# A change to a kernel

A Trainium2 kernel in Tile. Each change is traced through the code before it is run; then its result is given, and at the end why.

## The kernel

This version passes the check below. Parts that the changes do not touch are left out, as marked.

~~~python
from contextlib import ExitStack
import concourse.bass as bass
import concourse.tile as tile
from concourse import mybir
from concourse.masks import make_identity
from concourse._compat import with_exitstack
F32 = mybir.dt.float32
U32 = mybir.dt.uint32
I32 = mybir.dt.int32
U8 = mybir.dt.uint8
AF = mybir.ActivationFunctionType
ALU = mybir.AluOpType
AX = mybir.AxisListType
PSUM = bass.MemoryType.PSUM
DRAM = bass.MemoryType.DRAM
P = 128
EPS = 1e-5
GROUPS = 32
TAPS = 4
RATE = 0.999
class Queue:
    def __init__(self, tc, engine):
        self.tc, self.engine = tc, engine
# ... lines 24 to 53 left out
):
    nc = tc.nc
    B, C, L = x.shape
    CB = C // P
    DI = in_wT.shape[1] // 2
    DB = DI // P
    R = dt_wT.shape[0]
    N = a_log.shape[2]
    K = m.shape[0]
    KB = K // P
    T = 256
    NCH = L // T
    NG = 4
    G = N // NG
    HT = T // P
    LEAD = 3
    TT = 512
    NT = L // TT
    SUB = TT // P
    const = ctx.enter_context(tc.tile_pool(name="const", bufs=1))
    dram = ctx.enter_context(tc.tile_pool(name="dram", bufs=1, space=DRAM))
    ident = const.tile([P, P], F32, name="ident")
    make_identity(nc, ident)
    meanc = const.tile([P, P], F32, name="meanc")
    nc.gpsimd.memset(meanc, 1.0 / C)
    GS = C // GROUPS
# ... lines 80 to 84 left out
        pattern=[[-GS, P // GS], [0, GS]], channel_multiplier=1,
    )
    nc.gpsimd.affine_select(
        out=g3, in_=g3, compare_op=ALU.is_ge, fill=0.0, base=GS - 1,
        pattern=[[GS, P // GS], [0, GS]], channel_multiplier=-1,
    )
    one = const.tile([P, 1], F32, name="one")
    nc.gpsimd.memset(one, 1.0)
    epsc = const.tile([P, 1], F32, name="epsc")
    nc.gpsimd.memset(epsc, EPS)
    serb = const.tile([P, 1], F32, name="serb")
# ... lines 96 to 101 stand in the diff
    def rsqrt(nc, dst, var, work):
        nc.scalar.activation(dst, var, AF.Ln, bias=epsc)
        nc.scalar.activation(dst, dst, AF.Exp, scale=-0.5)
        nc.vector.tensor_mul(work, dst, dst)
        nc.vector.scalar_tensor_tensor(work, var, EPS, work, ALU.add, ALU.mult)
        nc.vector.tensor_scalar(work, work, -0.5, 1.5, ALU.mult, ALU.add)
        nc.vector.tensor_mul(dst, dst, work)
    def group_stats(nc, st, mu, rs, pool, psum):
        mv = pool.tile([P, CB, 2], F32, tag="gs_mv", name="gs_mv")
        for cb in range(CB):
            nc.vector.bn_aggr(mv[:, cb, :], st[:, cb].rearrange("p n s -> p (n s)"))
        w = pool.tile([P, CB, 2], F32, tag="gs_w", name="gs_w")
        pm = psum.tile([P, 2, T], F32, tag="mm", name="gs_pm")
# ... lines 115 to 121 left out
        pv = psum.tile([P, 2, T], F32, tag="mm", name="gs_pv")
        nc.tensor.matmul(pv[:, 0, :CB], gmat, d, start=True, stop=True)
        d2 = pool.tile([P, CB], F32, tag="gs_d2", name="gs_d2")
        rsqrt(nc, rs, pv[:, 0, :CB], d2)
    nc.scalar.preload_act_table_set("natural_log_exp_and_others")
    with ExitStack() as l0:
        nc = InOrder(tc, tc.nc)
        wp = l0.enter_context(tc.tile_pool(name="w0", bufs=1))
# ... lines 130 to 135 stand in the diff
        s1 = l0.enter_context(tc.tile_pool(name="s1", bufs=1))
        psa = l0.enter_context(tc.tile_pool(name="psa", bufs=2, space=PSUM))
# ... lines 138 to 146 stand in the diff
        def stats_load(b, cb, q):
            xl = t2.tile([P, 1, TT], F32, tag="xo", name="xl")
            nc.sync.dma_start(xl[:, 0], xv[b, :, cb, q * TT : (q + 1) * TT])
            return xl
        def stats_take(cb, q, xl):
            nc.vector.bn_stats(st0[:, cb, q, :], xl[:, 0])
        def stats_end(b):
            group_stats(nc, st0, gmu[0][b], grs[0][b], s1, ps)
# ... lines 155 to 200 stand in the diff
            for cb in range(CB):
                nc.tensor.matmul(
# ... lines 203 to 212 stand in the diff
        nc.vector.tensor_reduce(cws, cw, AX.X, ALU.add)
        nc.vector.tensor_mul(cws[:, :, 0], cws[:, :, 0], beta[:, :DB])
        nc.vector.tensor_add(cbias, cbias, cws[:, :, 0])
        carry = wp.tile([P, DB, N], F32, name="carry")
        halo = wp.tile([P, DB, TAPS - 1], F32, name="halo")
        chunks = [(b, c) for b in range(B) for c in range(NCH)]
        last = len(chunks) - 1
        U = DB * G
        PR = DB // 2
        state = [{} for _ in chunks]
        sts = {}
        def norms(i):
            b, c = chunks[i]
            s = state[i]
            def load_x():
                s["x"] = t2.tile([P, CB, T], F32, tag="x", name="x")
                nc.sync.dma_start(s["x"], xv[b, :, :, c * T : (c + 1) * T])
            def gn(cbs):
                d = s["x"]
                for cb in cbs:
                    nc.scalar.activation(
                        d[:, cb], d[:, cb], AF.Identity,
                        bias=gsh[b][:, cb : cb + 1], scale=grs[0][b][:, cb : cb + 1],
                    )
            def mean():
                s["pm"] = ps.tile([P, 2, T], F32, tag="mm", name="pm")
                for cb in range(CB):
                    nc.tensor.matmul(
                        s["pm"][:, 0], meanc, s["x"][:, cb], start=cb == 0, stop=cb == CB - 1
                    )
# ... lines 243 to 261 stand in the diff
                s["rs"] = s1.tile([P, 1, T], F32, tag="rs", name="rs")
                rs = s["rs"][:, 0]
# ... lines 264 to 283 stand in the diff
            pz = ps.tile([P, 2, T], F32, tag="mm", name="pz")
            for j in range(2):
                for cb in range(CB):
                    nc.tensor.matmul(
                        pz[:, j], win[:, cb, (j0 + j) * P : (j0 + j + 1) * P], d[:, cb],
                        start=cb == 0, stop=cb == CB - 1,
                    )
            return pz
        def silus(*tiles):
# ... lines 293 to 304 stand in the diff
                xi = t2.tile([P, 2, T + TAPS - 1], F32, tag="xi", name="xi")
                s["xi", p] = xi
                src = halo[:, pair]
                if c == 0:
                    src = nbeta[:, pair].to_broadcast([P, 2, TAPS - 1])
                nc.scalar.copy(xi[:, :, TAPS - 1 :], s.pop(("pz", p)))
                nc.gpsimd.tensor_copy(xi[:, :, : TAPS - 1], src)
                nc.gpsimd.tensor_copy(halo[:, pair], xi[:, :, T:])
            def u_conv(p):
                xi = s.pop(("xi", p))
                cv = ps.tile([P, 2, T], F32, tag="mm", name="cv")
                s["cv", p] = cv
                for j in range(2):
                    for k in range(TAPS):
                        nc.tensor.matmul(
# ... lines 320 to 337 stand in the diff
                xd = s1.tile([XO + 2 * N, T], F32, tag="xd", name="xd")
                s["xd"] = xd
                nc.scalar.activation(
                    xd, s.pop("px")[: XO + 2 * N, 0], AF.Identity, bias=e32
                )
                s["bcd"] = drc.tile([2 * N, T], F32, tag="bcd", name="bcd")
                nc.sync.dma_start(s["bcd"], xd[XO:])
                s["B"], s["C"] = [], []
            def spread(key, pool, off, g):
                t = pool.tile([P, NG, T], F32, tag="bc", name=f"{key}{g}")
                nc.sync.dma_start(
                    t, s["bcd"][off + g * NG : off + (g + 1) * NG].partition_broadcast(P)
# ... lines 350 to 356 stand in the diff
                        s["pd", p][:, j], wdt[:, db * P : (db + 1) * P], s["xd"][: R + 1],
# ... lines 358 to 364 stand in the diff
                nc.scalar.activation(s["delta", p], s.pop(("pd", p)), AF.Relu)
            def d_exp(p):
                e = s["e", p]
                nc.scalar.activation(e, e, AF.Exp, scale=-1.0)
                s["q", p] = s1.tile([P, 2, T], F32, tag="q", name="q")
# ... lines 370 to 376 stand in the diff
                s["lg", p] = lg
                nc.scalar.activation(lg, s.pop(("e", p)), AF.Ln, bias=one)
            def d_min(p):
                q = s["q", p]
                nc.vector.scalar_tensor_tensor(
                    q, s.pop(("lg", p)), 1.25 * 2.0**-23, q, ALU.add, ALU.min
                )
            def d_sum(p):
                d = s["delta", p]
                nc.gpsimd.tensor_add(d, d, s.pop(("q", p)))
                if c > 0:
                    if p == 0:
                        s["a0"] = t2.tile([P, DB, N], F32, tag="a0", name="a0")
                    nc.gpsimd.tensor_mul(
                        s["a0"][:, 2 * p : 2 * p + 2], A[:, 2 * p : 2 * p + 2],
                        d[:, :, 0:1].to_broadcast([P, 2, N]),
                    )
            def d_first(p):
                if c > 0:
# ... lines 396 to 405 stand in the diff
                    nc.scalar.activation(
# ... lines 407 to 429 stand in the diff
                    (29 + g, lambda g=g: spread("C", bC, N, g)),
                ]
            return parts
        def back(i):
            b, c = chunks[i]
            s = state[i]
            def load_x(cp):
                s["xo", cp] = t2.tile([P, 2, T], F32, tag="xo", name="xo")
                nc.sync.dma_start(
                    s["xo", cp], xv[b, :, 2 * cp : 2 * cp + 2, c * T : (c + 1) * T]
                )
            def mm(cb):
                if cb % 2 == 0:
                    s["po", cb // 2] = ps.tile([P, 2, T], F32, tag="mm", name="po")
                for db in range(DB):
                    nc.tensor.matmul(
                        s["po", cb // 2][:, cb % 2], wout[:, db, cb * P : (cb + 1) * P],
                        s["z"][:, db], start=db == 0, stop=db == DB - 1,
                    )
            def add(cp):
                xo = s.pop(("xo", cp))
                nc.vector.tensor_add(xo, xo, s.pop(("po", cp)))
                if c == 0 and cp == 0:
                    sts[b] = s1.tile([P, CB, NCH, 6], F32, tag="st1", name=f"st1_{b}")
                for j in range(2):
                    nc.vector.bn_stats(sts[b][:, 2 * cp + j, c, :], xo[:, j])
                nc.sync.dma_start(x1d[b][:, 2 * cp : 2 * cp + 2, c * T : (c + 1) * T], xo)
            def end():
                if c == NCH - 1:
                    group_stats(nc, sts[b], gmu[1][b], grs[1][b], s1, ps)
# ... lines 460 to 471 stand in the diff
            mine = pieces[(c - 1) * n : c * n] if c > 0 and b + 1 < B else []
            parts = []
            for k, (cb, q) in enumerate(mine):
                def take(cb=cb, q=q, box=[]):
# ... lines 476 to 509 stand in the diff
                    dA[:, n], state[i]["delta", db // 2][:, db % 2], AF.Exp,
                    scale=A[:, db, m : m + 1],
                )
            dAs[k] = dA
# ... lines 514 to 542 stand in the diff
                    )
        def turn(i, p):
            ys = s1.tile([P, HT, 2, P], F32, tag="ys", name="ys")
            nc.scalar.copy(ys, pys[i, p])
            py = psy.tile([P, 2, T], F32, tag="py", name="py")
# ... lines 548 to 555 left out
            pys[i, p] = py
        def gate(i, p):
            z = state[i]["z"][:, 2 * p : 2 * p + 2]
            nc.vector.tensor_mul(z, pys.pop((i, p)), z)
# ... lines 560 to 608 stand in the diff
    nc = tc.nc
    exd = [[dram.tile([P, KB, TT], F32, name=f"exd{b}_{t}") for t in range(NT)] for b in range(B)]
    l1 = ctx.enter_context(tc.tile_pool(name="l1", bufs=1))
    mrow = l1.tile([P, KB, C], F32, name="mrow")
    nc.sync.dma_start(mrow, m.rearrange("(kb p) c -> p kb c", p=P))
    mn = l1.tile([P, CB, K], F32, name="mn")
# ... lines 615 to 621 stand in the diff
    def inv_norm(dst, ss, work):
        nc.vector.tensor_scalar_max(ss, ss, 1e-24)
        nc.scalar.activation(dst, ss, AF.Ln)
        nc.scalar.activation(dst, dst, AF.Exp, scale=-0.5)
# ... lines 626 to 629 left out
    with ExitStack() as s:
        p1 = s.enter_context(tc.tile_pool(name="p1", bufs=1))
        p2 = s.enter_context(tc.tile_pool(name="p2", bufs=2))
        ps_t = s.enter_context(tc.tile_pool(name="ps_t", bufs=1, space=PSUM))
        ps_s = s.enter_context(tc.tile_pool(name="ps_s", bufs=2, space=PSUM))
        ps_x = s.enter_context(tc.tile_pool(name="ps_x", bufs=1, space=PSUM))
        ps_e = s.enter_context(tc.tile_pool(name="ps_e", bufs=2, space=PSUM))
        for kh in range(KH):
# ... lines 638 to 641 left out
            for cb in range(CB):
                nc.tensor.matmul(pn, ones, sq[:, cb], start=cb == 0, stop=cb == CB - 1)
            ss = p2.tile([P, TT], F32, tag="sc", name="ssm")
            nc.vector.tensor_copy(ss, pn)
            r = p2.tile([P, 1, TT], F32, tag="ex", name="rm")
# ... lines 647 to 659 stand in the diff
            nc.sync.dma_start(xf, x1d[b][:, :, t * TT : (t + 1) * TT])
            for cb in range(CB):
                nc.vector.tensor_scalar(
# ... lines 663 to 665 left out
            xT = p2.tile([P, SUB, C], F32, tag="xT", name="xT")
# ... lines 667 to 670 left out
            pt = ps_t.tile([P, C], F32, tag="pt", name="pt")
# ... lines 672 to 683 left out
        def exT_part(ex, exT, i, kh):
            px = ps_x.tile([P, KBH, P], F32, tag="px", name="px")
            for q in range(KBH):
                kb = kh * KBH + q
                nc.tensor.transpose(px[:, q], ex[:, kb * P : (kb + 1) * P], ident)
# ... lines 689 to 701 stand in the diff
        r_next = lengths(nxt)
        behind = None
        late = None
        def transpose_late(kh):
            if late is not None:
                ex, exT, i, k = late
                exT_part(ex, exT, i, kh)
                if kh == KH - 1 and i == SUB - 1:
                    b, t = tiles[k]
                    nc.sync.dma_start(exd[b][t], exT)
        for k in range(len(tiles)):
            cur, r = nxt, r_next
# ... lines 714 to 720 stand in the diff
                for kh in range(KH):
                    cols = slice(kh * TT, (kh + 1) * TT)
                    for cb in range(CB):
                        nc.tensor.matmul(
# ... lines 725 to 731 stand in the diff
                den = p2.tile([P, 1], F32, tag="den", name="den")
                nc.scalar.activation(ex, pc, AF.Exp, scale=r[:, i : i + 1], accum_out=den)
                nc.vector.reciprocal(den, den)
                nc.vector.tensor_scalar_mul(ex, ex, den)
                mx = p2.tile([P, 8], F32, tag="mx", name="mx")
                nc.vector.max(mx, sc)
                ix = p2.tile([P, 8], U32, tag="ix", name="ix")
# ... lines 739 to 791 stand in the diff
    from concourse.bass_utils import run_bass_kernel_spmd
    v = {k[3:] if k[0] == "L" else k: np.asarray(a) for k, a in inputs.items()}
    def blocks(a):
        return np.swapaxes(a.reshape(-1, P, *a.shape[1:]), 0, 1)
# ... lines 796 to 827 left out
~~~

## The check

Each version is built for the chip and then run in the instruction-level simulator with its race detector on. The run must end, and the outputs must be finite and agree with the reference within bounds. A version can fail by a data race, a semaphore race, a deadlock, NaN or inf, wrong values, a read of memory that it has not written, or a refusal by the build. The simulator fills memory that was never written with NaN and refuses most reads of bytes that still belong to an earlier tile. Tile gives a tile its slot at its first write; tiles of one tag take their slots in the order in which the code first writes them, while other ready work may be reordered; a deadlock over slots is found when the kernel is built. The race detector takes semaphore waits and drains, with what follows from them, as order. Queue order serves between TensorE's matmuls and transposes, except in the row-tile case below; on another engine it does not order a compute instruction's write after an earlier compute instruction's read, whatever the distance. It also counts as data races, when nothing orders them, two engines on one PSUM bank and 32-partition quadrant, reads included; two matmuls from different row tiles of one tiling mode into one bank and quadrant; and two Pool instructions in which different Q7 cores both read or both write the same 16 partitions, the cores being counted from each operand's start partition. A wait on an engine's compute instruction covers its earlier compute instructions. Most reads of SBUF or PSUM bytes last written under another tensor's name are refused, padding included.

## Change 1, to the kernel above

~~~diff
--- before.py
+++ after.py
@@ -96,6 +96,8 @@
     nc.gpsimd.memset(serb, -0.75 * 3.0**-0.5)
     gmu = [[const.tile([P, CB], F32, name=f"gmu{i}_{b}") for b in range(B)] for i in range(2)]
     grs = [[const.tile([P, CB], F32, name=f"grs{i}_{b}") for b in range(B)] for i in range(2)]
+    ROW = C + 16
+    tabs = [dram.tile([K, ROW], F32, name=f"tab{i}") for i in range(2)]
     x1d = [dram.tile([P, CB, L], F32, name=f"x1d{b}") for b in range(B)]
     xv = x.rearrange("b (cb p) t -> b p cb t", p=P)
     ov = out.rearrange("b (cb p) t -> b p cb t", p=P)
@@ -130,6 +132,7 @@
         bB = l0.enter_context(tc.tile_pool(name="bB", bufs=G))
         bC = l0.enter_context(tc.tile_pool(name="bC", bufs=G))
         ub = l0.enter_context(tc.tile_pool(name="ub", bufs=2))
+        uh = l0.enter_context(tc.tile_pool(name="uh", bufs=4))
         t2 = l0.enter_context(tc.tile_pool(name="t2", bufs=2))
         fed = l0.enter_context(tc.tile_pool(name="fed", bufs=LEAD))
         dl = l0.enter_context(tc.tile_pool(name="dl", bufs=DB // 2))
@@ -138,9 +141,9 @@
         psy = l0.enter_context(tc.tile_pool(name="psy", bufs=1, space=PSUM))
         ps = l0.enter_context(tc.tile_pool(name="ps", bufs=2, space=PSUM))
         drc = l0.enter_context(tc.tile_pool(name="drc", bufs=2, space=DRAM))
-        def load(shape, src, name, pool=wp):
-            t = pool.tile(shape, F32, name=name)
-            nc.sync.dma_start(t, src)
+        def load(shape, src, name, queue=nc.sync):
+            t = wp.tile(shape, F32, name=name)
+            queue.dma_start(t, src)
             return t
         gsh = [wp.tile([P, CB], F32, name=f"gsh{b}") for b in range(B)]
         st0 = s1.tile([P, CB, L // TT, 6], F32, name="st0")
@@ -155,46 +158,44 @@
             nc.vector.tensor_mul(gsh[b], gmu[0][b], grs[0][b])
             nc.vector.tensor_scalar_mul(gsh[b], gsh[b], -1.0)
         pieces = [(cb, q) for cb in range(CB) for q in range(L // TT)]
-        for cb, q in pieces:
-            stats_take(cb, q, stats_load(0, cb, q))
-        stats_end(0)
         lnw = load([P, CB], ln_w, "lnw")
         lnb = load([P, CB], ln_b, "lnb")
+        cw = load([P, DB, TAPS], conv_w, "cw")
+        cbias = load([P, DB], conv_b, "cbias")
         win = wp.tile([P, CB, 2 * DI], F32, name="win")
         for h in range(2):
             nc.sync.dma_start(
                 win[:, :, h * DI : (h + 1) * DI],
                 in_wT[:, h * DI : (h + 1) * DI].rearrange("(cb p) j -> p cb j", p=P),
             )
-        cw = load([P, DB, TAPS], conv_w, "cw")
-        cbias = load([P, DB], conv_b, "cbias")
         XO = 64
         wxp = wp.tile([P, DB, XO + 2 * N], F32, name="wxp")
         nc.gpsimd.memset(wxp[:, :, R:XO], 0.0)
         xpv = xp_wT.rearrange("(db p) j -> p db j", p=P)
-        nc.sync.dma_start(wxp[:, :, :R], xpv[:, :, :R])
-        nc.sync.dma_start(wxp[:, :, XO:], xpv[:, :, R:])
+        nc.scalar.dma_start(wxp[:, :, :R], xpv[:, :, :R])
+        nc.scalar.dma_start(wxp[:, :, XO:], xpv[:, :, R:])
         e32 = wp.tile([XO + 2 * N, 1], F32, name="e32")
         nc.gpsimd.memset(e32, 0.0)
         nc.gpsimd.memset(e32[R : R + 1], 1.0)
         wdt = wp.tile([R + 1, DI], F32, name="wdt")
-        nc.sync.dma_start(wdt[:R], dt_wT)
-        nc.sync.dma_start(
+        nc.scalar.dma_start(wdt[:R], dt_wT)
+        nc.scalar.dma_start(
             wdt[R : R + 1].rearrange("o (db p) -> o db p", p=P), dt_b.rearrange("p db -> db p")
         )
-        A = load([P, DB, N], a_log, "A")
+        A = load([P, DB, N], a_log, "A", nc.scalar)
         nc.scalar.activation(A, A, AF.Exp)
         nc.scalar.mul(A, A, -1.0)
         BIG = 1e25
         nc.vector.tensor_scalar_min(A, A, -1e-22)
-        dsk = load([P, DB], d_skip, "dsk")
-        wout = load([P, DB, C], out_wT.rearrange("(db p) c -> p db c", p=P), "wout")
-        cd = wp.tile([P, DB, TAPS, P], F32, name="cd")
-        dD = wp.tile([P, DB, P], F32, name="dD")
-        for db in range(DB):
-            for k in range(TAPS):
-                nc.vector.tensor_scalar_mul(cd[:, db, k], ident, cw[:, db, k : k + 1])
-            nc.gpsimd.tensor_scalar_mul(dD[:, db], ident, dsk[:, db : db + 1])
+        dsk = load([P, DB], d_skip, "dsk", nc.scalar)
+        big = []
+        for k in range(CB * L // (NG * T)):
+            cb, q = k // (L // (NG * T)), k % (L // (NG * T))
+            xl = (bB, bC)[k % 2].tile([P, NG, T], F32, tag="bc", name="xl0")
+            nc.sync.dma_start(
+                xl.rearrange("p n t -> p (n t)"), xv[0, :, cb, q * NG * T : (q + 1) * NG * T]
+            )
+            big.append((cb, q, xl))
         JB = 2 * DB
         pb = ps.tile([P, 2, T], F32, tag="mm", name="pb")
         for j in range(JB):
@@ -203,10 +204,23 @@
                     pb[:, 0, j : j + 1], win[:, cb, j * P : (j + 1) * P], lnb[:, cb : cb + 1],
                     start=cb == 0, stop=cb == CB - 1,
                 )
+        for cb in range(CB):
+            nc.scalar.mul(win[:, cb], win[:, cb], lnw[:, cb : cb + 1])
+        cd = wp.tile([P, DB, TAPS, P], F32, name="cd")
+        dD = wp.tile([P, DB, P], F32, name="dD")
+        for db in range(DB):
+            for k in range(TAPS):
+                nc.gpsimd.tensor_scalar_mul(cd[:, db, k], ident, cw[:, db, k : k + 1])
+            nc.gpsimd.tensor_scalar_mul(dD[:, db], ident, dsk[:, db : db + 1])
+        for cb, q, xl in big:
+            flat = xl.rearrange("p n t -> p (n t)")
+            for h in range(NG * T // TT):
+                nc.vector.bn_stats(
+                    st0[:, cb, q * NG * T // TT + h, :], flat[:, h * TT : (h + 1) * TT]
+                )
+        stats_end(0)
         beta = wp.tile([P, JB], F32, name="beta")
         nc.vector.tensor_copy(beta, pb[:, 0, :JB])
-        for cb in range(CB):
-            nc.scalar.mul(win[:, cb], win[:, cb], lnw[:, cb : cb + 1])
         nbeta = wp.tile([P, DB, 1], F32, name="nbeta")
         nc.vector.tensor_scalar_mul(nbeta[:, :, 0], beta[:, :DB], -1.0)
         cws = wp.tile([P, DB, 1], F32, name="cws")
@@ -243,19 +257,17 @@
             def centre():
                 d = s["x"]
                 nc.vector.tensor_sub(d, d, s.pop("pm")[:, 0:1, :].to_broadcast([P, CB, T]))
-            def square():
-                s["sq"] = []
-                for h in range(CB // 2):
-                    sq = t2.tile([P, 2, T], F32, tag="e", name="sq")
-                    nc.scalar.activation(sq, s["x"][:, 2 * h : 2 * h + 2], AF.Square)
-                    s["sq"].append(sq)
-            def var():
-                s["pv"] = ps.tile([P, 2, T], F32, tag="mm", name="pv")
+            def square(q):
+                s["sq"] = s1.tile([P, 2, T], F32, tag="sq", name="sq")
+                nc.scalar.activation(s["sq"], s["x"][:, 2 * q : 2 * q + 2], AF.Square)
+            def var(q):
+                if q == 0:
+                    s["pv"] = ps.tile([P, 2, T], F32, tag="mm", name="pv")
                 sq = s.pop("sq")
-                for cb in range(CB):
+                for j in range(2):
                     nc.tensor.matmul(
-                        s["pv"][:, 0], meanc, sq[cb // 2][:, cb % 2],
-                        start=cb == 0, stop=cb == CB - 1,
+                        s["pv"][:, 0], meanc, sq[:, j],
+                        start=q == 0 and j == 0, stop=2 * q + j == CB - 1,
                     )
             def root():
                 s["ve"] = s1.tile([P, T], F32, tag="ve", name="ve")
@@ -264,20 +276,22 @@
                 nc.scalar.activation(s["ve"], s.pop("pv")[:, 0], AF.Identity, bias=epsc)
                 nc.scalar.activation(rs, s["ve"], AF.Ln)
                 nc.scalar.activation(rs, rs, AF.Exp, scale=-0.5)
+            engine = nc.vector if i == 0 else nc.gpsimd
             def newton():
                 ve, rs = s.pop("ve"), s["rs"][:, 0]
-                nc.gpsimd.tensor_mul(ve, ve, rs)
-                nc.gpsimd.tensor_mul(ve, ve, rs)
-                nc.gpsimd.tensor_scalar(ve, ve, -0.5, 1.5, ALU.mult, ALU.add)
-                nc.gpsimd.tensor_mul(rs, rs, ve)
+                engine.tensor_mul(ve, ve, rs)
+                engine.tensor_mul(ve, ve, rs)
+                engine.tensor_scalar(ve, ve, -0.5, 1.5, ALU.mult, ALU.add)
+                engine.tensor_mul(rs, rs, ve)
             def scale():
                 d = s["x"]
-                nc.gpsimd.tensor_mul(d, d, s.pop("rs").to_broadcast([P, CB, T]))
+                engine.tensor_mul(d, d, s.pop("rs").to_broadcast([P, CB, T]))
             h = CB // 2
             return [
-                (4, load_x), (8, lambda: gn(range(h))), (9, lambda: gn(range(h, CB))),
-                (10, mean), (13, centre), (15, square), (16, var), (17, root), (18, newton),
-                (19, scale),
+                (-6, load_x), (1, lambda: gn(range(h))), (3, lambda: gn(range(h, CB))),
+                (9, mean), (11, centre), (14, lambda: square(0)), (15, lambda: var(0)),
+                (16, lambda: square(1)), (17, lambda: var(1)), (18, root), (19, newton),
+                (20, scale),
             ]
         def in_proj(i, j0):
             d = state[i]["x"]
@@ -293,12 +307,12 @@
             for t in tiles:
                 nc.scalar.activation(t, t, AF.Silu)
             nc.scalar.preload_act_table_set("natural_log_exp_and_others")
+        def u_of(i, db):
+            return state[i]["u", 2 * db // DB][:, db % (DB // 2)]
         def front(i):
             b, c = chunks[i]
             s = state[i]
             def u_mm(p):
-                if p == 0:
-                    s["u"] = ub.tile([P, DB, T], F32, tag="u", name="u")
                 s["pz", p] = in_proj(i, 2 * p)
             def u_xi(p):
                 pair = slice(2 * p, 2 * p + 2)
@@ -320,18 +334,21 @@
                             cv[:, j], cd[:, 2 * p + j, k], xi[:, j, k : k + T],
                             start=k == 0, stop=k == TAPS - 1,
                         )
-            def u_out(p):
+            def u_out(p, func=AF.Identity):
+                if p % 2 == 0:
+                    s["u", p // 2] = uh.tile([P, DB // 2, T], F32, tag="u", name="u")
                 cv = s.pop(("cv", p))
                 for j in range(2):
                     db = 2 * p + j
                     nc.scalar.activation(
-                        s["u"][:, db], cv[:, j], AF.Identity, bias=cbias[:, db : db + 1]
-                    )
-            def x_mm():
-                s["px"] = ps.tile([P, 2, T], F32, tag="mm", name="px")
-                for db in range(DB):
+                        u_of(i, db), cv[:, j], func, bias=cbias[:, db : db + 1]
+                    )
+            def x_mm(dbs=range(DB)):
+                if dbs[0] == 0:
+                    s["px"] = ps.tile([P, 2, T], F32, tag="mm", name="px")
+                for db in dbs:
                     nc.tensor.matmul(
-                        s["px"][: XO + 2 * N, 0], wxp[:, db], s["u"][:, db],
+                        s["px"][: XO + 2 * N, 0], wxp[:, db], u_of(i, db),
                         start=db == 0, stop=db == DB - 1,
                     )
             def x_out():
@@ -350,7 +367,7 @@
                 )
                 s[key].append(t)
             def d_mm(p):
-                s["pd", p] = ps.tile([P, 2, T], F32, tag="mm", name="pd")
+                s["pd", p] = psy.tile([P, 2, T], F32, tag="py", name="pd")
                 for j in range(2):
                     db = 2 * p + j
                     nc.tensor.matmul(
@@ -358,7 +375,7 @@
                         start=True, stop=True,
                     )
             def d_abs(p):
-                e = t2.tile([P, 2, T], F32, tag="e", name="e")
+                e = s1.tile([P, 2, T], F32, tag="e", name="e")
                 s["e", p] = e
                 s["delta", p] = dl.tile([P, 2, T], F32, tag="delta", name="delta")
                 nc.scalar.activation(e, s["pd", p], AF.Abs)
@@ -370,7 +387,7 @@
                 nc.scalar.activation(s["q", p], e, AF.Square, bias=serb, scale=3.0**-0.5)
             def d_series(p):
                 q = s["q", p]
-                nc.gpsimd.tensor_scalar(q, q, 0.8125, 1.0, ALU.add, ALU.mult)
+                nc.gpsimd.tensor_scalar(q, q, 1.0, 0.8125, ALU.mult, ALU.add)
                 nc.gpsimd.tensor_mul(q, q, s["e", p])
             def d_log(p):
                 lg = psy.tile([P, 2, T], F32, tag="py", name="lg")
@@ -396,10 +413,10 @@
                     a0 = s["a0"][:, 2 * p : 2 * p + 2]
                     nc.scalar.activation(a0, a0, AF.Exp)
             def z_mm(p):
+                s["pz", DB + p] = in_proj(i, DB + 2 * p)
+            def z_out(p):
                 if p == 0:
                     s["z"] = ub.tile([P, DB, T], F32, tag="z", name="z")
-                s["pz", DB + p] = in_proj(i, DB + 2 * p)
-            def z_out(p):
                 pz = s.pop(("pz", DB + p))
                 for j in range(2):
                     db = 2 * p + j
@@ -407,23 +424,38 @@
                         s["z"][:, db], pz[:, j], AF.Identity,
                         bias=beta[:, DB + db : DB + db + 1],
                     )
+            if i == 0:
+                return (
+                    u_mm, u_xi, u_conv, u_out, x_mm, x_out, spread, z_mm, z_out,
+                    [
+                        [
+                            lambda p=p, fn=fn: fn(p)
+                            for fn in (d_mm, d_abs, d_exp, d_series, d_log, d_min, d_sum)
+                        ]
+                        for p in range(PR)
+                    ],
+                )
+            u_at, xi_at, c_at, o_at = [-9, -7, -3, 1], [-7, -6, -1, 2], [-5, -1, 3, 5], [-2, 0, 4, 7]
+            x_at = 11
+            if i == 1:
+                u_at, xi_at, c_at, o_at = [2, 3, 6, 8], [3, 4, 7, 9], [5, 7, 9, 10], [6, 8, 10, 11]
+                x_at = 13
+            z_at = [17, 19, 20, 22]
             parts = []
             for p in range(PR):
                 parts += [
-                    (2 * p, lambda p=p: u_mm(p)), (2 * p + 1, lambda p=p: u_xi(p)),
-                    (2 * p + 3, lambda p=p: u_conv(p)), (2 * p + 4, lambda p=p: u_out(p)),
-                    (16 + 2 * p, lambda p=p: z_mm(p)), (17 + 2 * p, lambda p=p: z_out(p)),
+                    (u_at[p], lambda p=p: u_mm(p)), (xi_at[p], lambda p=p: u_xi(p)),
+                    (c_at[p], lambda p=p: u_conv(p)), (o_at[p], lambda p=p: u_out(p)),
+                    (z_at[p], lambda p=p: z_mm(p)), (z_at[p] + 1, lambda p=p: z_out(p)),
                 ]
-            parts += [(12, x_mm), (13, x_out)]
-            for p in range(PR):
-                k = 17 + 8 * p
-                d = 1 if p == 3 else 0
+                k = 19 + 8 * p
                 parts += [
                     (k, lambda p=p: d_mm(p)), (k + 1, lambda p=p: d_abs(p)),
-                    (k + 2 + d, lambda p=p: d_exp(p)), (k + 3 + d, lambda p=p: d_series(p)),
-                    (k + 4 + d, lambda p=p: d_log(p)), (k + 5 + d, lambda p=p: d_min(p)),
-                    (k + 6 + d, lambda p=p: d_sum(p)), (k + 7 + d, lambda p=p: d_first(p)),
+                    (k + 2, lambda p=p: d_exp(p)), (k + 3, lambda p=p: d_series(p)),
+                    (k + 3, lambda p=p: d_log(p)), (k + 4, lambda p=p: d_min(p)),
+                    (k + 5, lambda p=p: d_sum(p)), (k + 6, lambda p=p: d_first(p)),
                 ]
+            parts += [(x_at, x_mm), (x_at + 1, x_out)]
             for g in range(G):
                 parts += [
                     (26 + g, lambda g=g: spread("B", bB, 0, g)),
@@ -460,12 +492,12 @@
                 state[i].clear()
             parts = []
             for cp in range(CB // 2):
-                k = 10 + 3 * cp
+                k, k1, k2 = [(7, 8, 10), (12, 14, 16)][cp]
                 parts += [
-                    (6 + 3 * cp, lambda cp=cp: load_x(cp)), (k, lambda cp=cp: mm(2 * cp)),
-                    (k + 1, lambda cp=cp: mm(2 * cp + 1)), (k + 3, lambda cp=cp: add(cp)),
+                    (k - 2, lambda cp=cp: load_x(cp)), (k, lambda cp=cp: mm(2 * cp)),
+                    (k1, lambda cp=cp: mm(2 * cp + 1)), (k2, lambda cp=cp: add(cp)),
                 ]
-            return parts + [(17, end)]
+            return parts + [(21, end)]
         def stats_parts(i):
             b, c = chunks[i]
             n = 6
@@ -476,34 +508,42 @@
                     stats_take(cb, q, box.pop())
                 def fetch(cb=cb, q=q, box=take.__defaults__[2]):
                     box.append(stats_load(b + 1, cb, q))
-                parts += [(18 + 2 * k, fetch), (20 + 2 * k, take)]
+                parts += [(19 + 2 * k, fetch), (21 + 2 * k, take)]
             if mine and mine[-1] == pieces[-1]:
                 parts.append((31, lambda: stats_end(b + 1)))
             return parts
         units = [(i, db, g) for i in range(len(chunks)) for db in range(DB) for g in range(G)]
-        bus, dAs, pys = {}, {}, {}
+        bus, dAs, hcs, pys = {}, {}, {}, {}
+        def start(i, db):
+            c = chunks[i][1]
+            s = state[i]
+            du = t2.tile([P, 1, T], F32, tag="du", name="du")
+            s["du", db] = du
+            d = s["delta", db // 2][:, db % 2]
+            nc.gpsimd.tensor_mul(du[:, 0], d, u_of(i, db))
+            nc.gpsimd.memset(d[:, 0:1], BIG)
+            if c > 0:
+                s["inj", db] = t2.tile([P, N], F32, tag="inj", name="inj")
+                nc.gpsimd.tensor_mul(s["inj", db], s["a0"][:, db], carry[:, db])
         def feed(k):
             i, db, g = units[k]
             c = chunks[i][1]
             s = state[i]
-            if g == 0:
-                s["du"] = t2.tile([P, 1, T], F32, tag="du", name="du")
-                d = s["delta", db // 2][:, db % 2]
-                nc.gpsimd.tensor_mul(s["du"][:, 0], d, s["u"][:, db])
-                nc.gpsimd.memset(d[:, 0:1], BIG)
-                if c > 0:
-                    s["inj"] = t2.tile([P, N], F32, tag="inj", name="inj")
-                    nc.gpsimd.tensor_mul(s["inj"], s["a0"][:, db], carry[:, db])
             bu = fed.tile([P, NG, T], F32, tag="bu", name="bu")
-            nc.gpsimd.tensor_mul(bu, s["B"][g], s["du"].to_broadcast([P, NG, T]))
+            nc.gpsimd.tensor_mul(bu, s["B"][g], s["du", db].to_broadcast([P, NG, T]))
             if c > 0:
                 nc.gpsimd.tensor_add(
-                    bu[:, :, 0], bu[:, :, 0], s["inj"][:, g * NG : (g + 1) * NG]
+                    bu[:, :, 0], bu[:, :, 0], s["inj", db][:, g * NG : (g + 1) * NG]
                 )
             bus[k] = bu
+        def aside(k):
+            return k % U == 10
         def decay(k):
             i, db, g = units[k]
-            dA = psa.tile([P, NG, T], F32, tag="dA", name="dA")
+            if aside(k):
+                dA = s1.tile([P, NG, T], F32, tag="dS", name="dS")
+            else:
+                dA = psa.tile([P, NG, T], F32, tag="dA", name="dA")
             for n in range(NG):
                 m = g * NG + n
                 nc.scalar.activation(
@@ -514,29 +554,35 @@
         def scan(k):
             i, db, g = units[k]
             b, c = chunks[i]
-            dA, bu = dAs.pop(k), bus.pop(k)
+            dA, bu = dAs[k], bus.pop(k)
             h = dA.rearrange("p n t -> p (n t)")
             nc.vector.tensor_tensor_scan(
                 h, h, bu.rearrange("p n t -> p (n t)"), 0.0, ALU.mult, ALU.add
             )
-            hc = t2.tile([P, NG, T], F32, tag="hc", name="hc")
-            nc.vector.tensor_mul(hc, dA, state[i]["C"][g])
+            if not aside(k):
+                weigh(k, nc.vector)
             if c < NCH - 1:
                 nc.scalar.copy(carry[:, db, g * NG : (g + 1) * NG], dA[:, :, T - 1])
             if db % 2 == 0 and g == 0:
                 pys[i, db // 2] = psy.tile([P, HT, 2, P], F32, tag="yT", name="yT")
-            yT = pys[i, db // 2]
             if g == 0:
                 for hf in range(HT):
                     nc.tensor.matmul(
-                        yT[:, hf, db % 2], state[i]["u"][:, db, hf * P : (hf + 1) * P], dD[:, db],
-                        start=db % 2 == 0 and hf == 0, stop=False,
+                        pys[i, db // 2][:, hf, db % 2], u_of(i, db)[:, hf * P : (hf + 1) * P],
+                        dD[:, db], start=db % 2 == 0 and hf == 0, stop=False,
                         skip_group_check=True,
                     )
+        def weigh(k, engine):
+            i, db, g = units[k]
+            hcs[k] = t2.tile([P, NG, T], F32, tag="hc", name="hc")
+            engine.tensor_mul(hcs[k], dAs.pop(k), state[i]["C"][g])
+        def gather(k):
+            i, db, g = units[k]
+            hc = hcs.pop(k)
             for n in range(NG):
                 for hf in range(HT):
                     nc.tensor.matmul(
-                        yT[:, hf, db % 2], hc[:, n, hf * P : (hf + 1) * P], ident,
+                        pys[i, db // 2][:, hf, db % 2], hc[:, n, hf * P : (hf + 1) * P], ident,
                         is_transpose=True, start=False,
                         stop=db % 2 == 1 and g == G - 1 and n == NG - 1 and hf == HT - 1,
                         skip_group_check=True,
@@ -560,49 +606,95 @@
         def all_of(parts):
             for _, fn in sorted(parts, key=lambda e: e[0]):
                 fn()
-        all_of(norms(0))
-        late = front(0)
-        all_of([e for e in late if e[0] < 12])
-        silus(state[0]["u"])
-        all_of([e for e in late if 12 <= e[0] < U])
-        all_of(norms(1))
+        n0, n1 = ([fn for _, fn in norms(i)] for i in range(2))
+        n0.pop(0)()
+        n1.pop(0)()
+        wout = load([P, DB, C], out_wT.rearrange("(db p) c -> p db c", p=P), "wout")
+        zrow = t2.tile([P, NG, T], F32, tag="hc", name="zrow")
+        nc.gpsimd.memset(zrow, 0.0)
+        for tab in tabs:
+            for kb in range(KB):
+                nc.sync.dma_start(
+                    tab[kb * P : (kb + 1) * P],
+                    zrow.rearrange("p n t -> p (n t)")[:, :ROW],
+                )
+        for fn in n0:
+            fn()
+        u_mm, u_xi, u_conv, u_out, x_mm, x_out, spread, z_mm, z_out, dl0 = front(0)
+        nc.scalar.preload_act_table_set("silu_and_others")
+        for step in (
+            lambda: u_mm(0), lambda: u_xi(0), lambda: u_mm(1), lambda: u_conv(0),
+            lambda: u_xi(1), lambda: u_out(0, AF.Silu), lambda: u_mm(2), lambda: u_conv(1),
+            lambda: u_xi(2), lambda: u_out(1, AF.Silu), lambda: u_mm(3), lambda: u_conv(2),
+            lambda: u_xi(3), lambda: u_out(2, AF.Silu), lambda: u_conv(3),
+            lambda: x_mm(range(DB - 2)), n1[0], n1[1], lambda: u_out(3, AF.Silu),
+            lambda: x_mm(range(DB - 2, DB)),
+        ):
+            step()
+        nc.scalar.preload_act_table_set("natural_log_exp_and_others")
+        x_out()
+        for g in range(G):
+            spread("B", bB, 0, g)
+            spread("C", bC, N, g)
+        for fn in dl0[0]:
+            fn()
+        start(0, 0)
         for k in range(LEAD):
             feed(k)
         decay(0)
-        table = []
+        start(0, 1)
+        for step in (
+            dl0[1][0], n1[2], n1[3], dl0[1][1], n1[4], n1[5], dl0[1][2], lambda: z_mm(0), n1[6],
+            n1[7], dl0[1][3], dl0[1][4], n1[8], n1[9], lambda: z_out(0), lambda: z_mm(1), n1[10],
+            lambda: z_out(1),
+        ):
+            step()
+        table = [
+            (0, 0, lambda: z_mm(2)), (1, 0, lambda: z_out(2)),
+            (1, 0, lambda: z_mm(3)), (2, 0, lambda: z_out(3)),
+            (1, 0, dl0[1][5]), (1, 0, dl0[1][6]),
+        ]
+        table += [(n, 0, fn) for n, fn in zip((2, 3, 4, 5, 5, 6, 7), dl0[2])]
+        table += [(n, 0, fn) for n, fn in zip((6, 7, 14, 15, 15, 16, 17), dl0[3])]
+        for i in range(len(chunks)):
+            at = i * U
+            if i < last:
+                table += [(at + n, 1, fn) for n, fn in front(i + 1)]
+            def activate(i=i):
+                u = [state[i + 1]["u", h] for h in range(2)] if i < last else []
+                silus(state[i]["z"], *u)
+            table.append((at + (8 if i > 0 else 11), 2, activate))
+            if i + 1 < last:
+                table += [(max(at + n, 0), 3, fn) for n, fn in norms(i + 2)]
+            if i > 0:
+                table += [(at + n, 4, fn) for n, fn in back(i - 1)]
+            table += [(at + n, 5, fn) for n, fn in stats_parts(i)]
+        table.sort(key=lambda e: e[:2])
+        n_units = len(units)
         for k, (i, db, g) in enumerate(units):
             w = k % U
-            if w == 0:
-                table = [(n - U, fn) for n, fn in late if n >= U]
-                if i < last:
-                    late = front(i + 1)
-                    table += [e for e in late if e[0] < U]
-                    table.append(
-                        (11, lambda i=i: silus(state[i + 1]["u"], state[i]["z"]))
-                    )
-                else:
-                    late = []
-                    table.append((11, lambda i=i: silus(state[i]["z"])))
-                if i + 1 < last:
-                    table += norms(i + 2)
-                if i > 0:
-                    table += back(i - 1)
-                table += stats_parts(i)
-                table.sort(key=lambda e: e[0])
-            if k + 1 < len(units):
+            if k + 1 < n_units and not aside(k + 1):
                 decay(k + 1)
             if w % (2 * G) == 0 and k > 0:
                 turn(*((i, w // (2 * G) - 1) if w else (i - 1, PR - 1)))
-            if w % (2 * G) == 4 and k > 4:
-                gate(*((i, w // (2 * G) - 1) if w > 4 else (i - 1, PR - 1)))
-            while table and table[0][0] <= w:
-                table.pop(0)[1]()
+            late_gate = i == 0 and w // (2 * G) == 1
+            if w % (2 * G) == (6 if late_gate else 2) and k > 2:
+                gate(*((i, w // (2 * G) - 1) if w > 2 else (i - 1, PR - 1)))
+            while table and table[0][0] <= k:
+                table.pop(0)[2]()
+            if k + 4 < n_units and aside(k + 4):
+                decay(k + 4)
             scan(k)
-            if k + LEAD < len(units):
+            if k > 0 and aside(k - 1):
+                weigh(k - 1, nc.gpsimd)
+            for n in (k, k - 1):
+                if n in hcs:
+                    gather(n)
+            if k + LEAD < n_units:
                 feed(k + LEAD)
-            if w == U - 1:
-                while table:
-                    table.pop(0)[1]()
+            if (k + 5) % G == 0 and 2 * G <= k + 5 < n_units:
+                start(*units[k + 5][:2])
+        assert not table and not hcs
         turn(last, PR - 1)
         gate(last, PR - 1)
         all_of(back(last))
@@ -615,7 +707,7 @@
     nc.sync.dma_start(mn, mT.rearrange("(cb p) k -> p cb k", p=P))
     ones = l1.tile([P, P], F32, name="ones")
     nc.gpsimd.memset(ones, 1.0)
-    esum = l1.tile([P, KB, C], F32, name="esum")
+    p3 = ctx.enter_context(tc.tile_pool(name="q3", bufs=2))
     KH = K // TT
     KBH = KB // KH
     tiles = [(b, t) for b in range(B) for t in range(NT)]
@@ -647,13 +739,8 @@
             wk = p1.tile([P, TT], F32, tag="wk", name="wkm")
             inv_norm(r[:, 0], ss, wk)
             nc.vector.tensor_mul(mn[:, :, cols], mn[:, :, cols], r.to_broadcast([P, CB, TT]))
-        iota_i = p1.tile([P, K], I32, name="iota_i")
-        nc.gpsimd.iota(iota_i, pattern=[[1, K]], base=0, channel_multiplier=0)
-        iota = p1.tile([P, K], F32, name="iota")
-        nc.vector.tensor_copy(iota, iota_i)
-        hits = p1.tile([P, K], F32, name="hits")
-        nc.gpsimd.memset(hits, 0.0)
-        nc.gpsimd.memset(esum, 0.0)
+        for kb in range(KB):
+            nc.gpsimd.tensor_scalar(mrow[:, kb], mrow[:, kb], RATE, 0.0, ALU.mult, ALU.add)
         def load_xf(k):
             b, t = tiles[k]
             xf = p2.tile([P, CB, TT], F32, tag="xf", name="xf")
@@ -689,13 +776,26 @@
             nc.scalar.copy(
                 exT[:, kh * KBH : (kh + 1) * KBH, i * P : (i + 1) * P], px
             )
-        def esum_part(oh, xT, kb):
+        def match(s, xT, i, fx, ix):
+            dg = p2.tile([P, P], F32, tag="dg", name="dg")
+            nc.scalar.mul(dg, ident, fx)
+            pr = ps_e.tile([P, TT], F32, tag="pe", name="pr")
+            nc.tensor.matmul(pr[:, :P], ones, dg, start=True, stop=True)
+            sel = p2.tile([P, P], F32, tag="sel", name="sel")
+            nc.vector.tensor_scalar(sel, pr[:, :P], fx, None, ALU.is_equal)
+            return sel
+        def add_rows(s, xT, i, fx, ix, sel):
+            tab = tabs[s % 2]
+            at = bass.IndirectOffsetOnAxis(ap=ix[:, 0:1], axis=0)
+            rows = p2.tile([P, ROW], F32, tag="rows", name="rows")
+            nc.gpsimd.indirect_dma_start(rows, None, tab, at)
             pe = ps_e.tile([P, C], F32, tag="pe", name="pe")
-            for i in range(SUB):
-                nc.tensor.matmul(
-                    pe, oh[:, i, kb * P : (kb + 1) * P], xT[:, i], start=i == 0, stop=i == SUB - 1
-                )
-            nc.vector.tensor_add(esum[:, kb], esum[:, kb], pe)
+            nc.tensor.matmul(pe, sel, xT[:, i], start=True, stop=True)
+            cnt = p2.tile([P, 1], F32, tag="cnt", name="cnt")
+            nc.vector.tensor_reduce(cnt, sel, AX.X, ALU.add)
+            nc.vector.tensor_add(rows[:, :C], rows[:, :C], pe)
+            nc.vector.tensor_add(rows[:, C : C + 1], rows[:, C : C + 1], cnt)
+            nc.gpsimd.indirect_dma_start(tab, at, rows, None)
         nxt = load_xf(0)
         for i in range(SUB):
             turn(nxt, i)
@@ -714,7 +814,6 @@
             xf, xT, _ = cur
             if k + 1 < len(tiles):
                 nxt = load_xf(k + 1)
-            oh = p2.tile([P, SUB, K], F32, tag="oh", name="oh")
             exT = p2.tile([P, KB, TT], F32, tag="exT", name="exT")
             for i in range(SUB):
                 pc = ps_s.tile([P, K], F32, tag="pc", name="pc")
@@ -725,7 +824,11 @@
                             pc[:, cols], xf[:, cb, i * P : (i + 1) * P], mn[:, cb, cols],
                             start=cb == 0, stop=cb == CB - 1,
                         )
+                    if kh == KH - 1 and behind is not None:
+                        sel = match(*behind)
                     transpose_late(kh)
+                if behind is not None:
+                    add_rows(*behind, sel)
                 sc = p2.tile([P, K], F32, tag="sc", name="sc")
                 nc.scalar.copy(sc, pc)
                 ex = p2.tile([P, K], F32, tag="ex", name="ex")
@@ -739,53 +842,62 @@
                 nc.vector.max_index(ix, mx, sc)
                 fx = p2.tile([P, 1], F32, tag="fx", name="fx")
                 nc.vector.tensor_copy(fx, ix[:, 0:1])
-                nc.vector.tensor_scalar(oh[:, i], iota, fx, None, ALU.is_equal)
-                nc.gpsimd.tensor_add(hits, hits, oh[:, i])
+                behind = k * SUB + i, xT, i, fx, ix
                 late = ex, exT, i, k
                 if k + 1 < len(tiles):
                     turn(nxt, i)
-                if behind is not None:
-                    for kb in range(i * KB // SUB, (i + 1) * KB // SUB):
-                        esum_part(*behind, kb)
             if k + 1 < len(tiles):
                 r_next = lengths(nxt)
-            behind = oh, xT
+        add_rows(*behind, match(*behind))
         for kh in range(KH):
             transpose_late(kh)
-        for kb in range(KB):
-            esum_part(*behind, kb)
-        pk = ps_t.tile([P, C], F32, tag="pt", name="pk")
-        for kb in range(KB):
-            nc.tensor.matmul(
-                pk[:, kb : kb + 1], hits[:, kb * P : (kb + 1) * P], one, start=True, stop=True
+    with ExitStack() as s:
+        pr3 = s.enter_context(tc.tile_pool(name="r3", bufs=2))
+        ps_o = s.enter_context(tc.tile_pool(name="qo", bufs=8, space=PSUM))
+        def new_m(kb):
+            e = []
+            for i, tab in enumerate(tabs):
+                e.append(pr3.tile([P, ROW], F32, tag=f"e{i}", name=f"e{i}"))
+                nc.sync.dma_start(e[i], tab[kb * P : (kb + 1) * P])
+            nc.vector.tensor_add(e[0][:, : C + 1], e[0][:, : C + 1], e[1][:, : C + 1])
+            rc = pr3.tile([P, 1], F32, tag="rc", name="rc")
+            nc.vector.tensor_scalar(rc, e[0][:, C : C + 1], 1.0, 1e-6, ALU.mult, ALU.add)
+            nc.vector.reciprocal(rc, rc)
+            nc.vector.tensor_scalar(
+                e[0][:, :C], e[0][:, :C], rc, 1.0 - RATE, ALU.mult, ALU.mult
             )
-        rc = p1.tile([P, KB], F32, name="rc")
-        nc.vector.tensor_scalar_add(rc, pk[:, :KB], 1e-6)
-        nc.vector.reciprocal(rc, rc)
-        for kb in range(KB):
-            nc.scalar.mul(mrow[:, kb], mrow[:, kb], RATE)
-            nc.vector.tensor_scalar(
-                esum[:, kb], esum[:, kb], rc[:, kb : kb + 1], 1.0 - RATE, ALU.mult, ALU.mult
-            )
-            nc.vector.tensor_add(mrow[:, kb], mrow[:, kb], esum[:, kb])
-    with ExitStack() as s:
-        p3 = s.enter_context(tc.tile_pool(name="q3", bufs=3))
-        ps_o = s.enter_context(tc.tile_pool(name="qo", bufs=8, space=PSUM))
-        for b, t in tiles:
-            tok = slice(t * TT, (t + 1) * TT)
-            exT = p3.tile([P, KB, TT], F32, tag="exT", name="exT1")
-            nc.sync.dma_start(exT, exd[b][t])
-            xt = p3.tile([P, CB, TT], F32, tag="xt", name="xt1")
-            nc.sync.dma_start(xt, x1d[b][:, :, tok])
-            for cb in range(CB):
-                po = ps_o.tile([P, TT], F32, tag="po", name="po1")
+            nc.vector.tensor_add(mrow[:, kb], mrow[:, kb], e[0][:, :C])
+        FIRST = 2
+        for k0 in range(0, len(tiles), FIRST):
+            some = tiles[k0 : k0 + FIRST]
+            ld, pos = [], {}
+            for b, t in some:
+                exT = p3.tile([P, KB, TT], F32, tag="exT", name="exT1")
+                nc.sync.dma_start(exT, exd[b][t])
+                xt = p3.tile([P, CB, TT], F32, tag="xt", name="xt1")
+                nc.sync.dma_start(xt, x1d[b][:, :, t * TT : (t + 1) * TT])
+                ld.append((exT, xt))
+            def mm(j, cb, kb):
+                if kb == 0:
+                    pos[j, cb] = ps_o.tile([P, TT], F32, tag="po", name="po1")
+                nc.tensor.matmul(
+                    pos[j, cb], mrow[:, kb, cb * P : (cb + 1) * P], ld[j][0][:, kb],
+                    start=kb == 0, stop=kb == KB - 1,
+                )
+            if k0 == 0:
                 for kb in range(KB):
-                    nc.tensor.matmul(
-                        po, mrow[:, kb, cb * P : (cb + 1) * P], exT[:, kb],
-                        start=kb == 0, stop=kb == KB - 1,
-                    )
-                nc.vector.tensor_add(xt[:, cb], xt[:, cb], po)
-            nc.sync.dma_start(ov[b, :, :, tok], xt)
+                    new_m(kb)
+                    for j in range(len(some)):
+                        for cb in range(CB):
+                            mm(j, cb, kb)
+            for j, (b, t) in enumerate(some):
+                xt = ld[j][1]
+                for cb in range(CB):
+                    if k0 > 0:
+                        for kb in range(KB):
+                            mm(j, cb, kb)
+                    nc.vector.tensor_add(xt[:, cb], xt[:, cb], pos.pop((j, cb)))
+                nc.sync.dma_start(ov[b, :, :, t * TT : (t + 1) * TT], xt)
 def kernel(**inputs):
     import numpy as np
     import concourse.bacc as bacc
~~~

### Trace

1. The hunks, in order.
 - Adds DRAM tiles `tabs` [K, C+16] and pool `uh` (4 buffers). `load` takes a queue.
 - Prologue: batch 0 statistics now go through `big` tiles in `bB`/`bC`. `pb` is written before `stats_end(0)` and read after it. `cd` moves to Pool, and several weight loads move to the scalar queue.
 - `norms`: `sq` is split in two single-buffer pieces. Newton runs on Vector for chunk 0.
 - `front`: `u` becomes two half tiles, `pd` moves to tag `py`, `e` moves to `s1`, and the times are new.
 - `back` and `stats_parts` get new times. `start`, `aside`, `weigh`, `gather` and tag `dS` are new.
 - Driver: one table over absolute k, `zrow` zeroes `tabs`, chunk 0 is ordered by hand.
 - Codebook: one-hot sums are replaced by `match` and `add_rows` with gather and scatter on `tabs`. `q3` opens early and `new_m` feeds the last phase.

2. Shapes. Four entries in `u_at` give PR=4 and DB=8; two `cp` times give CB=4, so C=512. The times fit G=4, N=16, U=32. L is not printed. With B>1 the old statistics schedule would need L of 2048, so NCH=8; then `big` holds 4*2048/1024 = 8 tiles, four in each pool, exactly the buffers.

3. Do the PSUM `mm` slots (2) cycle in the prologue? `pb` stays open until `tensor_copy(beta...)`, which stands behind `stats_end(0)` on Vector. `group_stats` then opens `pm` and `pv`. Were slots rotated, `pv` would need the slot of `pb`, whose reader stands behind `rsqrt`, which needs `pv`. Slots come from a free pool, however, so `pv` takes the slot of `pm`. The old table had the same shape and passed: at 17 `d_mm` opened `pd`, then `end` opened `pm` and `pv`, with `d_abs` only at 18. The readers of `pm` are in left-out lines, unchanged.

4. `mm` in steady state, as intervals modulo 32. `pz`: 23-25, 25-26, 29-31, 1-2. `cv`: 27-30, 31-0, 3-4, 5-7. `po`: 7-10, 12-16. `pm`: 9-11. `px`: 11-12. `pv`: 15-18. z: 17-18, 19-20, 20-21, 22-23. At k=11 `px` opens beside `pm` only. At 17 z opens beside `pv` only. At 25, 31 and 20 the sort is stable, so the ties are `xi(0)` before `u_mm(1)`, `conv(1)` before `xi(2)`, and `z_out(1)` before `z_mm(2)`. Never more than two are open. Chunk 1's own times (2..11, x at 13) also give at most two, because out(2) at 10 precedes conv(3).

5. Tag `py` has one buffer for `pd`, `lg` and `py`. `pd` opens at 19, 27, 3, 11 and is read a step later. `lg` lives 22-23, 30-31, 6-7, 14-15. `turn` and `gate` live 0-2, 8-10, 16-18, 24-26. These are disjoint. In chunk 0 `turn(0,0)` at 8 is gated at 14 and `lg(3)` is written at 15. `d_min` is at 16, yet `turn(0,1)` is emitted earlier at 16. Is that a cycle? TensorE waits for `d_min` on Vector; `d_min` needs `lg` and the Pool result `q`, both from step 15, and no Vector work before it needs the turn. TensorE only waits.

6. Does `start` see finished deltas? For chunk i+1, `d_first` falls at 25, 33, 41, 49. `start` for db 0, 2, 4, 6 falls at 27, 35, 43, 51. Each `a0` is ready, and `memset(... BIG)` follows both the `a0` product and `du`. In chunk 0 `d_sum` is at 1, 7, 17 against starts at 3, 11, 19. `carry` for db 7 is written at 28-31 and read at 55. `du` holds two dbs, enough because `start` follows `feed(k+3)`.

7. The aside unit 10: `decay(10)` runs at k=6, after `start` for db 2 at k=3. `scan(10)` leaves it in `dS`. At 11 Pool runs `weigh(10)` with SBUF operands, legal for it, then gathers 11 and 10. Both belong to pair 1, whose bank was begun at 8 and is turned at 16. `dAs` and `hcs` are popped once each.

8. Other rings. `x` of chunk i+2 loads at -6 (w 26), after the last z matmul at 22. For chunk 2 the load at 0 waits for `z_mm(3)` at 1, which needs no later sync DMA. `u` halves are rewritten at 30 and 4, after the old readers at 12 and 28. `z` is rewritten at 18, after `back` at 14. `xd` is rewritten at 12, after `d_mm(3)` at 11. B spreads at 26+g follow feeds at 25+g, and C spreads at 29+g follow weighs at 28+g. Silu is at 8 before the gate at 10, and at 11 before 14 in chunk 0. The last table entry is last*32+21, so the assert holds.

9. Space, first phase, in bytes with L=2048: const about 1888; w0 78400; bB and bC 32768; z 16384; uh 16384; fed 12288; dl 8192; t2 27840; s1 with `dS` 4096 about 16672. The sum is near 210816 against about 208 KiB, leaving about 2 KiB. It fits, narrowly. In the second phase (K=1024 assumed) `oh`, `esum`, `iota` and `hits` leave about 60 KiB, while `q3`, `rows`, `dg` and `sel` add about 54.

10. Duplicate indices in the scatter: the Trainium skill's DMA page says one writer lands. `sel[p,j]` is `fx[j] == fx[p]`, so `sel.T @ xT` gives every duplicate token the complete sum, and `cnt` the complete count. All duplicates write the same row, whichever lands. `tabs[s % 2]` is read again two steps later; Tile orders the accesses to that tile, so scatter s-2 precedes gather s. Columns 513..527 were zeroed from `zrow`.

11. Lifetimes there: at i=0 `add_rows` reads the old xT before `turn(nxt, 0)` first writes the third xT. `ix` and `fx` are each held one iteration with two buffers. `pr` and `pe` share two banks with quick readers.

12. Last phase: 2 tiles x 4 cb = 8 accumulators in 8 banks. `new_m(kb)` sums the two tables, divides by count+1e-6 and adds to `mrow` already scaled by RATE: the old formula. Each `pos` group starts at kb=0 in its own bank.

13. Forecast: no fault appears on the printed lines. The riskiest new access is the scatter with repeated indices, closed by `sel` making all duplicates equal; the builder's view of whole DRAM tiles in `indirect_dma_start` and the narrow SBUF margin remain as doubts. A pass is expected.

Verdict before the run: it passes the check (chance of passing: 77 in 100).

### Result

The version passed the check. It also gave the right result on a Trainium2 chip.

## Why change 1 passed

A near version was refused by the build:

~~~text
ValueError: I-565: Engine Pool is invalid for TensorScalarPtr instruction. Must be DVE. A scalar_tensor_tensor runs only on the Vector engine (DVE), and the compiler refuses the program. Use nc.vector.scalar_tensor_tensor
  line 639, in kernel_body: fn()
  line 431, in <lambda>: lambda p=p, fn=fn: fn(p)
  line 390, in d_series: nc.gpsimd.scalar_tensor_tensor(q, q, 0.8125, s["e", p], ALU.add, ALU.mult)
  line 27, in traced: ins = call(*args, **kwargs)
~~~

From that version to this one:

~~~diff
--- before.py
+++ after.py
@@ -388,5 +388,6 @@
             def d_series(p):
                 q = s["q", p]
-                nc.gpsimd.scalar_tensor_tensor(q, q, 0.8125, s["e", p], ALU.add, ALU.mult)
+                nc.gpsimd.tensor_scalar(q, q, 1.0, 0.8125, ALU.mult, ALU.add)
+                nc.gpsimd.tensor_mul(q, q, s["e", p])
             def d_log(p):
                 lg = psy.tile([P, 2, T], F32, tag="py", name="lg")
@@ -497,5 +498,5 @@
                     (k1, lambda cp=cp: mm(2 * cp + 1)), (k2, lambda cp=cp: add(cp)),
                 ]
-            return parts + [(17, end)]
+            return parts + [(21, end)]
         def stats_parts(i):
             b, c = chunks[i]
@@ -642,4 +643,5 @@
             feed(k)
         decay(0)
+        start(0, 1)
         for step in (
             dl0[1][0], n1[2], n1[3], dl0[1][1], n1[4], n1[5], dl0[1][2], lambda: z_mm(0), n1[6],
@@ -651,5 +653,5 @@
             (0, 0, lambda: z_mm(2)), (1, 0, lambda: z_out(2)),
             (1, 0, lambda: z_mm(3)), (2, 0, lambda: z_out(3)),
-            (1, 0, dl0[1][5]), (1, 0, dl0[1][6]), (2, 0, lambda: start(0, 1)),
+            (1, 0, dl0[1][5]), (1, 0, dl0[1][6]),
         ]
         table += [(n, 0, fn) for n, fn in zip((2, 3, 4, 5, 5, 6, 7), dl0[2])]
~~~

The near version stopped in the build at `nc.gpsimd.scalar_tensor_tensor(q, q, 0.8125, s["e", p], ALU.add, ALU.mult)`. By the message, a `scalar_tensor_tensor` runs only on the Vector engine. That rule comes from the message.

The passing version keeps the work on Pool, but with `tensor_scalar(q, q, 1.0, 0.8125, ALU.mult, ALU.add)` and then `tensor_mul(q, q, s["e", p])`. Both forms give (q + 0.8125)·e. With `serb`, q enters as e²/3 − e/2 + 0.1875, so the bracket is 1 − e/2 + e²/3. `q` and `e` are `s1` tiles in SBUF, so Pool may touch them.

The riskiest new data path, the scatter with repeated indices, holds because `sel` is symmetric and gives every duplicate token the same row sum and the same `cnt`. The DMA page says one duplicate's write lands, so any of them is right. Alternating `tabs[s % 2]` keeps each read-modify-write on a table tile that Tile orders, and `zrow` fills every column before the first gather.

The trace in hindsight. The forecast was right. Steps 4, 5 and 10 carry it: the PSUM rotations and the duplicate rows. Step 2 is false: "would need L of 2048". Six pieces per chunk over L/256 − 1 chunks must cover 4·L/512 pieces, which L = 1024 also meets, so L was a guess; step 9's sum rests on it. Step 4's list omits the `group_stats` tiles of `end` at 21 and `stats_end` at 31, yet its bound holds. Step 3 leans on left-out lines of `group_stats`. No step examined the edited `d_series`, where the near version failed. The result settles the doubts about SBUF space and `indirect_dma_start` on whole DRAM tiles.

To carry over. When elementwise work on Pool is rewritten, check each instruction form for that engine: here the build takes `tensor_scalar` and `tensor_mul` on Pool but refuses `scalar_tensor_tensor`.
